# A change to a kernel

A Trainium2 kernel in raw Bass. Each change is traced through the code before it is run; then its result is given, and at the end why.

## The inputs

From the reference program:

~~~python
kernel_name = 'mk_macaron_d1_jaxref_r8_69cd41'
~~~

The reference program's inputs, by name, type and shape:

~~~text
L0_attn_hidden: float32 [8, 512, 128]
L0_attn_W_ctrl: float32 [128, 864]
L0_attn_b_ctrl: float32 [864]
L0_attn_W_block: float32 [64, 2, 2]
L0_attn_qconv_w: float32 [128, 4]
L0_attn_kconv_w: float32 [128, 4]
L0_attn_vconv_w: float32 [128, 4]
L0_attn_rms_m_w: float32 [8]
L0_attn_rms_v_w: float32 [128]
L0_attn_W_out: float32 [256, 128]
L0_attn_b_out: float32 [128]
L0_ffn_router_w: float32 [8, 128]
L0_ffn_gate_w: float32 [8, 512, 128]
L0_ffn_up_w: float32 [8, 512, 128]
L0_ffn_down_w: float32 [8, 128, 512]
~~~

## The kernel

This version passes the check below. Parts that the changes do not touch are left out, as marked.

~~~python
from contextlib import ExitStack
import numpy as np
import concourse.bass as bass
from concourse import mybir
P = 128
B, S, D = 8, 512, 128
H, HD, KT = 16, 8, 4
E, I = 8, 512
CH = I // P
NB = S // P
TILES = NB * B
TOP_K = 2
TOK = TILES * P
SLOT_TILES = TOK * TOP_K // P + E
R = 8
GATHER_LOOPS = SLOT_TILES // R
ADD_TILES = R // TOP_K
ADD_LOOPS = TILES // ADD_TILES
OH = 8
NPAIR = D // 2
BB = B // 2
C_UG, C_ANG, C_CAND, C_Q, C_K, C_V, C_A, C_BE, C_OG, C_END = np.cumsum(
    [0, D, D // 2, D, D, D, D, H, H, D]).tolist()
PAIR_ROWS = 5
HEAD_ROWS = 3 * HD + 2
FIRST = PAIR_ROWS * NPAIR + D
SECOND = HEAD_ROWS * H
QKV = 3 * D
CK = 4
NC = P // CK
PARTS = (0, 14, 24, NC)
PART = 14
READS = CK * (len(PARTS) - 1)
SEG = 8
NG = P // SEG
L_BU = 0
L_BC = L_BU + 2
L_BANG = L_BC + 2
L_WB = L_BANG + 1
L_RMSV = L_WB + 4
L_RMSM = L_RMSV + 2
L_BOG = L_RMSM + 1
L_BOUT = L_BOG + D
L_ID = L_BOUT + D
L_PAIR = L_ID + P
L_IOTA = L_PAIR + 2
L_TOK = L_IOTA + P
L_TRI = L_TOK + TILES
L_TAPS = L_TRI + P
L_END = L_TAPS + P
LN_EPS, RMS_EPS, NORM_EPS = 1e-5, 1e-6, 1e-12
TWO_PI = 2 * np.pi
TWO_PI_HI = 6.28125
TWO_PI_LO = TWO_PI - TWO_PI_HI
ROUND = 1.5 * 2 ** 23
PI_DOWN = 3.1415925
VEC_DOWN = 2.0 ** -20
VEC_CUT = 1e23
VEC_OVER = 2.0 ** 128 * VEC_DOWN ** 2
SCORE_FLOOR = -87.0
ALU = mybir.AluOpType
ACT = mybir.ActivationFunctionType
F32 = mybir.dt.float32
U32 = mybir.dt.uint32
I32 = mybir.dt.int32
AX = mybir.AxisListType
ds = bass.ds
RING_CREDIT = 2
ROWS_CREDIT = R
X_CREDIT, UP_CREDIT, SILU_CREDIT, H_CREDIT, TURN_CREDIT, HT_CREDIT, DOWN_CREDIT, EO_CREDIT = 1, 2, 2, 2, 2, 2, 2, 1
ARENA = 37600
STORES = 4
ROUTER_ORDER = (("T", 0), ("T", 1), ("L", 0), ("T", 2), ("L", 1), ("T", 3), ("L", 2), ("L", 3))
ROUTER_TURNS = 3 * NB
ROUTER_USES = ROUTER_TURNS + 3
BLOCK_USES = 2 + 16 + 12 + 10
RING_ROUTER1 = 0
RING_ATT = ROUTER_USES
STAGE_USES = 2 + 16 + 12
RING_ROUTER2 = RING_ATT + NB * BLOCK_USES
def over(ap, axis, n):
    a = ap.unsqueeze(axis)
    shape = list(a.shape)
    shape[axis] = n
    return a.broadcast_to(shape)
class Chain:
    def __init__(self, eng, sem):
        self.eng, self.sem, self.base, self.k, self.saved = eng, sem, 0, 0, []
    def link(self, ins):
        ins.then_inc(self.sem, 1)
        self.k += 1
        self.eng.wait_ge(self.sem, self.base + self.k)
    def restart(self):
        self.eng.sem_clear(self.sem)
        self.base, self.k = 0, 0
    def mark(self, ins):
        ins.then_inc(self.sem, 1)
        self.k += 1
        return self.k
    def reached(self, k):
        self.eng.wait_ge(self.sem, k)
    def enter(self, i, per):
        self.saved.append((self.base, self.k))
        self.base, self.k = self.base + self.k + i * per, 0
    def leave(self, rounds, per):
        assert self.k == per, (self.k, per)
        self.base, k = self.saved.pop()
        self.k = k + rounds * per
def macaron_kernel(nc, hidden, w_first, w_second, taps, tap_rows_in, bias_second, lane_consts, w_mem, w_vec, router_wt, gate_wt, up_wt, down_wt, out):
    ctx = ExitStack()
    with ctx:
        def sb(name, shape):
            return ctx.enter_context(nc.sbuf_tensor(name, shape, F32))
        def sem(name):
            return ctx.enter_context(nc.semaphore(name))
        X = sb("X", [P, TILES, D])
# ... lines 117 to 124 left out
        lc = sb("lc", [P, L_END])
# ... lines 126 to 129 left out
            def __init__(self, at):
                self.at = at
            def take(self, size):
                self.at += size
                assert self.at <= ARENA, self.at
                return arena[:, self.at - size:self.at]
# ... lines 136 to 143 left out
        eo = ffn.take(STORES * D).rearrange("p (k t) -> p k t", k=STORES)
# ... lines 145 to 147 left out
        second_tmp = ffn.take(SECOND)
        router_tmp = ffn.take(13 * TILES * E).rearrange("p (k m e) -> p k m e", k=13, e=E)
        rx = ffn.take(TILES * D).rearrange("p (n b d) -> p n b d", n=NB, d=D)
        rxT = ffn.take(2 * B * P).rearrange("p (k b t) -> p k b t", k=2, t=P)
        att = Space(0)
        region = att.take(B * C_OG)
        pair_rows = region[:, 0:PAIR_ROWS * B * NPAIR].rearrange("p (r b m) -> p r b m", b=B, m=NPAIR)
# ... lines 155 to 191 left out
        rows = run_space[:, 0:R * D].rearrange("p (r d) -> p r d", d=D)
        assert ffn.at <= att.at - SEG * 6 * BB * NG
        run = run_space.rearrange("p (l r c n) -> p l r c n", l=SEG, r=2, c=3)
# ... lines 195 to 208 left out
        order = sb("order", [P, E])
# ... lines 210 to 213 left out
        tok_w = sb("tok_w", [P, TOP_K, TILES])
        place = sb("place", [P, 3, TOP_K, TILES])
        base_tile = sb("base_tile", [P, 4, E])
        slot_of = ctx.enter_context(nc.sbuf_tensor("slot_of", [P, TOP_K, TILES], U32))
        token_of = ctx.enter_context(nc.sbuf_tensor("token_of", [P, SLOT_TILES], U32))
        ids_now = ctx.enter_context(nc.sbuf_tensor("ids_now", [P, 2, R // 2], U32))
        expert_f = sb("expert_f", [P, SLOT_TILES])
        expert_of = ctx.enter_context(nc.sbuf_tensor("expert_of", [P, SLOT_TILES], I32))
        sums = sb("sums", [P, 4, 2 * E])
        gate_ps = ctx.enter_context(nc.psum_tensor("gate_ps", [P, 2, I], F32))
        up_ps = ctx.enter_context(nc.psum_tensor("up_ps", [P, 2, I], F32))
        xt_ps = ctx.enter_context(nc.psum_tensor("xt_ps", [P, 4 * P], F32))
        eo_ps = ctx.enter_context(nc.psum_tensor("eo_ps", [P, 4 * P], F32))
        turn = ctx.enter_context(nc.psum_tensor("turn", [P, 2, 4 * P], F32))
        x_in, c_in, w_in, e_in, x_out = sem("x_in"), sem("c_in"), sem("w_in"), sem("e_in"), sem("x_out")
# ... lines 229 to 237 left out
        masks_ready, prefix_ready, onehot_ready, onehot_used, token_of_ready, slots_ready = (
            sem(n) for n in ("masks_ready", "prefix_ready", "onehot_ready", "onehot_used", "token_of_ready",
                             "slots_ready"))
        x_turned, xsT_ready, gate_ready, up_ready, silu_ready, h_ready, h_turned, hT_ready, down_done, eo_ready = (
            sem(n) for n in ("x_turned", "xsT_ready", "gate_ready", "up_ready", "silu_ready", "h_ready", "h_turned",
                             "hT_ready", "down_done", "eo_ready"))
        xn_stored = sem("xn_stored")
        r_centered, r_squared, r_var, r_std, rstd_ready, rxT_ready, rows_ready = (
            sem(n) for n in ("r_centered", "r_squared", "r_var", "r_std", "rstd_ready", "rxT_ready", "rows_ready"))
        rows_in = [sem(f"rows_in{k}") for k in range(R)]
        eo_stored = [sem(f"eo_stored{k}") for k in range(STORES)]
        rows_added, group_done = sem("rows_added"), sem("group_done")
        att_free, ctrl_ready, og_biased, gate_sig = (
            sem(n) for n in ("att_free", "ctrl_ready", "og_biased", "gate_sig"))
        ang_reduced, sines_done, sincos_ready, qk_squared, qk_ssq, qk_std, pre_done = (
# ... lines 253 to 261 left out
            sem(n) for n in ("vstd_ready", "rv_ready", "yv_ready", "y_taken", "weights_ready"))
        block = ctx.enter_context(nc.Block())
        xn_dram = nc.dram_tensor("xn_dram", [TOK, D], F32).ap()
        eo_dram = nc.dram_tensor("eo_dram", [SLOT_TILES * P, D], F32).ap()
        x_src = hidden.rearrange("b (n t) d -> t n b d", t=P)
        res = out.rearrange("b (n t) d -> t n b d", t=P)
        @block.sync
        def _(sp):
            def load_experts():
                sp.dma_start(gate_w, gate_wt).then_inc(e_in, 16)
                sp.dma_start(up_w, up_wt).then_inc(e_in, 16)
                sp.dma_start(down_w, down_wt).then_inc(e_in, 16)
            sp.dma_start(lc[:, :], lane_consts).then_inc(c_in, 16)
            sp.dma_start(rout_w[:, :], router_wt).then_inc(c_in, 16)
            for n in range(NB):
                sp.dma_start(X[:, n * B:(n + 1) * B, :], x_src[:, n]).then_inc(x_in, 16)
            load_experts()
            sp.dma_start(first_w[:, :], w_first).then_inc(w_in, 16)
            sp.dma_start(second_w[:, :, :], taps).then_inc(w_in, 16)
            sp.dma_start(second_tmp, w_second).then_inc(w_in, 16)
            sp.dma_start(tap_rows[:, :], tap_rows_in).then_inc(w_in, 16)
            sp.dma_start(second_b[:, :], bias_second).then_inc(w_in, 16)
            sp.dma_start(mem_w[:, :], w_mem).then_inc(w_in, 16)
            sp.dma_start(vec_w[:, :, :], w_vec).then_inc(w_in, 16)
            def experts(phase):
                for n in range(NB):
                    sp.wait_ge(rows_ready, NB * phase + n + 1)
                    sp.dma_start(xn_dram[n * B * P:(n + 1) * B * P, :].rearrange("(b t) d -> t b d", t=P),
                                 rx[:, n]).then_inc(xn_stored, 16)
                with sp.Fori(0, GATHER_LOOPS) as i:
                    for k in range(R):
                        sp.wait_ge(eo_ready, phase * SLOT_TILES + i * R + k + 1 + EO_CREDIT)
                        sp.dma_start(eo_dram[ds(i * (R * P) + k * P, P), :],
                                     eo[:, k % STORES, :]).then_inc(eo_stored[k % STORES], 16)
            experts(0)
            sp.wait_ge(att_free, NB + 1)
            load_experts()
            experts(1)
            for g in range(ADD_LOOPS):
                sp.wait_ge(group_done, ADD_LOOPS + g + 1)
                n, b0 = g * ADD_TILES // B, g * ADD_TILES % B
                sp.dma_start(res[:, n, b0:b0 + ADD_TILES],
                             X[:, g * ADD_TILES:(g + 1) * ADD_TILES, :]).then_inc(x_out, 16)
            sp.wait_ge(x_out, 16 * ADD_LOOPS)
        @block.tensor
        def _(pe):
            def bank(u):
                return turn[:, u % 2, :]
# ... lines 310 to 317 left out
            def router(u0, phase):
                u = u0
                for kind, n in ROUTER_ORDER:
                    if kind == "T":
                        pe.wait_ge(r_centered, NB * phase + n + 1)
                        for half in range(2):
                            pe.wait_ge(turn_free, u + 1)
                            for b in range(4):
                                last = pe.transpose(turn[:, u % 2, b * P:(b + 1) * P], rx[:, n, 4 * half + b, :],
                                                    ident)
                            last.then_inc(turned, 1)
                            u += 1
                    else:
                        pe.wait_ge(rxT_ready, 2 * (NB * phase + n + 1))
                        pe.wait_ge(turn_free, u + 1)
                        for b in range(B):
                            last = pe.matmul(turn[:, u % 2, b * E:(b + 1) * E], rxT[:, n % 2, b, :], rout_w[:, :],
                                             start=True, stop=True)
                        last.then_inc(turned, 1)
                        u += 1
                pe.wait_ge(turn_free, u + 1)
                pe.wait_ge(masks_ready, phase + 1)
                masks = router_tmp[:, 5].rearrange("p m e -> p (m e)")
                pe.matmul(turn[:, u % 2, 0:TILES * E], lc[:, L_TRI:L_TRI + P], masks, start=True, stop=True)
                pe.matmul(turn[:, u % 2, TILES * E:2 * TILES * E], ones[:, :], masks,
                          start=True, stop=True).then_inc(turned, 1)
                u += 1
                pe.wait_ge(turn_free, u + 1)
                pe.wait_ge(colsums_ready, phase + 1)
                pe.matmul(turn[:, u % 2, 0:2 * E], ones[:, :], sums[:, 0, :],
                          start=True, stop=True).then_inc(turned, 1)
                u += 1
                pe.wait_ge(turn_free, u + 1)
                groups = TOP_K * TILES // OH
                for i in range(groups):
                    pe.wait_ge(onehot_ready, phase * groups + i + 1)
                    for k in range(OH):
                        last = pe.matmul(turn[:, u % 2, 0:SLOT_TILES], onehot[:, i % 2, k, 0:P],
                                         onehot[:, i % 2, k, P:], start=i + k == 0,
                                         stop=i == groups - 1 and k == OH - 1)
                    last.then_inc(onehot_used, 1)
                pe.wait_ge(onehot_used, (phase + 1) * groups + 2)
                pe.sem_inc(turned, 1)
            def experts(phase):
                j0 = phase * SLOT_TILES
                pe.wait_ge(e_in, 48 * (phase + 1))
                pe.wait_ge(slots_ready, phase + 1)
                pe.wait_ge(turn_free, phase * (RING_ROUTER2 - RING_ROUTER1) + ROUTER_USES + RING_CREDIT)
                def turn_rows(i, k):
                    pe.wait_ge(rows_in[k % R], 16 * (phase * (GATHER_LOOPS + ADD_LOOPS) + i + k // R + 1))
                    pe.wait_ge(xsT_ready, j0 + i * R + k + X_CREDIT)
                    pe.transpose(xt_ps[:, 0:P], rows[:, k % R, :], ident).then_inc(x_turned, 1)
                def expert(i, k):
                    return pe.value_load(expert_of[0:1, ds(i * R + k, 1)], min_val=0, max_val=E - 1)
                def gate_up(i, k, e):
                    pe.wait_ge(xsT_ready, j0 + i * R + k + 1 + X_CREDIT)
                    pe.wait_ge(silu_ready, j0 + i * R + k + 1)
                    pe.matmul(gate_ps[:, k % 2, :], xsT[:, k % 2, :],
                              gate_w[:, ds(e, 1), :].rearrange("p a i -> p (a i)"),
                              start=True, stop=True).then_inc(gate_ready, 1)
                    pe.wait_ge(h_ready, j0 + i * R + k + 1)
                    pe.matmul(up_ps[:, k % 2, :], xsT[:, k % 2, :],
                              up_w[:, ds(e, 1), :].rearrange("p a i -> p (a i)"),
                              start=True, stop=True).then_inc(up_ready, 1)
                def turn_hidden(i, k):
                    pe.wait_ge(h_ready, j0 + i * R + k + 1 + H_CREDIT)
                    pe.wait_ge(hT_ready, j0 + i * R + k + 1)
                    for c in range(CH):
                        last = pe.transpose(turn[:, k % 2, c * P:(c + 1) * P], hid[:, k % 2, c * P:(c + 1) * P], ident)
                    last.then_inc(h_turned, 1)
                def down(i, k, e):
                    pe.wait_ge(hT_ready, j0 + i * R + k + 1 + HT_CREDIT)
                    pe.wait_ge(eo_ready, j0 + i * R + k + EO_CREDIT)
                    for c in range(CH):
                        last = pe.matmul(eo_ps[:, 0:D], hT[:, k % 2, c * P:(c + 1) * P],
                                         down_w[:, ds(e, 1), c, :].rearrange("p a d -> p (a d)"),
                                         start=(c == 0), stop=(c == CH - 1))
                    last.then_inc(down_done, 1)
                turn_rows(0, 0)
                turn_rows(0, 1)
                gate_up(0, 0, expert(0, 0))
                def body(i, first=False, last=False):
                    e_next = expert(i, 1)
                    for k in range(R):
                        if not last or k + 2 < R:
                            turn_rows(i, k + 2)
                        if not last or k + 1 < R:
                            gate_up(i, k + 1, e_next)
                        turn_hidden(i, k)
                        if k == 0:
                            e_before = None if first else expert(i, -1)
                            e_now = expert(i, 0)
                        e_then = expert(i, k + 2) if k + 2 < R or (k + 2 == R and not last) else e_next
                        if not (first and k == 0):
                            down(i, k - 1, e_before)
                        e_before, e_now, e_next = e_now, e_next, e_then
                    if last:
                        down(i, R - 1, e_before)
                body(0, first=True)
                with pe.Fori(1, GATHER_LOOPS - 1) as i:
                    body(i)
                body(GATHER_LOOPS - 1, last=True)
                pe.wait_ge(hT_ready, j0 + SLOT_TILES + HT_CREDIT)
# ... lines 421 to 446 left out
                def heads(r):
                    return head_rows[:, r].rearrange("p b h -> p (b h)")
                def pairs(r, bb):
                    return pair_rows[:, r, 2 * bb:2 * bb + 2, :].rearrange("p b m -> p (b m)")
# ... lines 451 to 507 left out
            def attention():
                pe.wait_ge(weights_ready, 1)
                stage(0, RING_ATT)
                with pe.Fori(0, NB - 1) as n:
                    stage(n + 1, RING_ATT + STAGE_USES + n * BLOCK_USES)
                    project(n, RING_ATT + 2 * STAGE_USES + n * BLOCK_USES)
                project(NB - 1, RING_ATT + STAGE_USES + (NB - 1) * BLOCK_USES)
# ... lines 515 to 522 left out
        def _(act):
# ... lines 524 to 529 left out
            def router(u0, phase):
                u = u0
                for kind, n in ROUTER_ORDER:
                    if kind == "T":
                        act.wait_ge(r_centered, NB * phase + n + 1)
                        if n >= 2:
                            act.wait_ge(r_var, NB * phase + n - 1)
                        act.activation(rsq[:, n % 2], rx[:, n], ACT.Square).then_inc(r_squared, 1)
                        for half in range(2):
                            act.wait_ge(turned, u + 1)
                            act.activation(rxT[:, n % 2, 4 * half:4 * half + 4, :],
                                           turn[:, u % 2, :].rearrange("p (b t) -> p b t", t=P),
                                           ACT.Copy).then_inc(rxT_ready, 1)
                            act.wait_ge(rxT_ready, 2 * (NB * phase + n) + half + 1)
                            act.sem_inc(turn_free, 1)
                            u += 1
                    else:
                        act.wait_ge(turned, u + 1)
                        act.activation(router_tmp[:, 0, n * B:(n + 1) * B, :],
                                       turn[:, u % 2, 0:B * E].rearrange("p (b e) -> p b e", e=E),
                                       ACT.Copy).then_inc(turn_free, 1)
                        u += 1
                act.wait_ge(r_var, NB * (phase + 1))
                act.activation(rstats[:, 3, :], rstats[:, 2, :], ACT.Sqrt, bias=eps_ln,
                               scale=1.0 / D).then_inc(r_std, 1)
                act.wait_ge(shifted, phase + 1)
                act.activation(router_tmp[:, 2], router_tmp[:, 1], ACT.Exp).then_inc(exps_ready, 1)
                act.wait_ge(turned, u + 1)
                act.activation(router_tmp[:, 8:10].rearrange("p k m e -> p (k m e)"), turn[:, u % 2, :],
                               ACT.Copy).then_inc(turn_free, 1)
                act.wait_ge(turned, u + 2)
                act.activation(sums[:, 1, :], turn[:, (u + 1) % 2, 0:2 * E], ACT.Copy).then_inc(turn_free, 1)
                act.wait_ge(turned, u + 3)
                act.activation(token_of[:, :], turn[:, u % 2, 0:SLOT_TILES], ACT.Copy).then_inc(token_of_ready, 1)
                act.wait_ge(token_of_ready, phase + 1)
                act.sem_inc(turn_free, 1)
            def experts(phase):
                j0 = phase * SLOT_TILES
                def gate_silu(i, k):
                    act.wait_ge(gate_ready, j0 + i * R + k + 1)
                    act.wait_ge(h_ready, j0 + i * R + k + 1)
                    act.activation(silu[:, k % 2, :], gate_ps[:, k % 2, :], ACT.Silu).then_inc(silu_ready, 1)
                def copy_hidden(i, k):
                    act.wait_ge(h_turned, j0 + i * R + k + 1 + TURN_CREDIT)
                    act.wait_ge(down_done, j0 + i * R + k + 1)
                    act.activation(hT[:, k % 2, :], turn[:, k % 2, :], ACT.Copy).then_inc(hT_ready, 1)
                def body(i, last=False):
                    for k in range(R):
                        if not last or k + 1 < R:
                            gate_silu(i, k + 1)
                        copy_hidden(i, k)
                gate_silu(0, 0)
                with act.Fori(0, GATHER_LOOPS - 1) as i:
                    body(i)
                body(GATHER_LOOPS - 1, last=True)
            def src(par, u, k0, k1):
                return turn[:, (par + u) % 2, k0 * P:k1 * P]
# ... lines 587 to 716 left out
            def attention():
                stage(0, RING_ATT, first=True)
                sines(0, first=True)
                with act.Fori(0, NB - 1) as n:
                    prepare(n)
                    stage(n + 1, RING_ATT + STAGE_USES + n * BLOCK_USES)
                    rotation_out(n, RING_ATT + 2 * STAGE_USES + n * BLOCK_USES)
                    sines(n + 1)
                    memory_out(n, RING_ATT + 2 * STAGE_USES + n * BLOCK_USES)
                prepare(NB - 1)
                rotation_out(NB - 1, RING_ATT + STAGE_USES + (NB - 1) * BLOCK_USES)
                memory_out(NB - 1, RING_ATT + STAGE_USES + (NB - 1) * BLOCK_USES)
# ... lines 729 to 737 left out
        def _(dve):
            chain = Chain(dve, dve_step)
            link = chain.link
            def layernorm(layer, x_block):
                link(dve.tensor_reduce(stats[:, 0, :], x_block, AX.X, ALU.add))
                link(dve.tensor_scalar(stats[:, 2, :], stats[:, 0, :], 1.0 / D, None, ALU.mult))
                dve.tensor_tensor(xn[:, :, :], x_block, over(stats[:, 2, :], 2, D), ALU.subtract).then_inc(centered, 1)
                dve.wait_ge(squared, layer + 1)
                dve.tensor_reduce(stats[:, 0, :], sq, AX.X, ALU.add).then_inc(var_ready, 1)
                dve.wait_ge(std_ready, layer + 1)
                link(dve.reciprocal(stats[:, 3, :], stats[:, 1, :]))
                dve.tensor_tensor(xn[:, :, :], xn[:, :, :], over(stats[:, 3, :], 2, D), ALU.mult).then_inc(xn_ready, 1)
            def router(u0, phase):
# ... lines 751 to 768 left out
                def per_tile(a):
                    return over(a, 2, E)
# ... lines 771 to 825 left out
                link(dve.tensor_scalar(tile, tile, ROUND, None, ALU.add))
                link(dve.tensor_scalar(tile, tile, ROUND, None, ALU.subtract))
                link(dve.scalar_tensor_tensor(row, tile, -float(P), num, ALU.mult, ALU.add))
                dve.tensor_copy(slot_of[:, :, :], num)
                tiles = lc[:, L_IOTA:L_IOTA + SLOT_TILES]
                for i in range(TOP_K * TILES // OH):
                    c, m = i * OH // TILES, i * OH % TILES
                    dve.wait_ge(onehot_used, phase * TOP_K * TILES // OH + i + 1)
                    dve.tensor_tensor(onehot[:, i % 2, :, 0:P], over(lc[:, L_IOTA:L_IOTA + P], 1, OH),
                                      over(row[:, c, m:m + OH], 2, P), ALU.is_equal)
                    for k in range(OH):
                        last = dve.tensor_scalar(onehot[:, i % 2, k, P:], tiles, tile[:, c, m + k:m + k + 1],
                                                 lc[:, L_TOK + m + k:L_TOK + m + k + 1], ALU.is_equal, ALU.mult)
                    last.then_inc(onehot_ready, 1)
                link(dve.tensor_scalar(expert_f[:, :], tiles, first[:, 1:2], None, ALU.is_ge))
                for e in range(2, E):
                    link(dve.scalar_tensor_tensor(expert_f[:, :], tiles, first[:, e:e + 1], expert_f[:, :],
                                                  ALU.is_ge, ALU.add))
                dve.tensor_copy(expert_of[:, :], expert_f[:, :]).then_inc(slots_ready, 1)
            def experts(phase):
                j0 = phase * SLOT_TILES
                def copy_rows(i, k):
                    dve.wait_ge(x_turned, j0 + i * R + k + 1 + ROWS_CREDIT)
                    dve.wait_ge(up_ready, j0 + i * R + k + 1)
                    dve.tensor_copy(xsT[:, k % 2, :], xt_ps[:, 0:P]).then_inc(xsT_ready, 1)
                def hidden_product(i, k):
                    dve.wait_ge(silu_ready, j0 + i * R + k + 1 + SILU_CREDIT)
                    dve.wait_ge(up_ready, j0 + i * R + k + 1 + UP_CREDIT)
                    dve.wait_ge(h_turned, j0 + i * R + k + 1)
                    dve.tensor_tensor(hid[:, k % 2, :], silu[:, k % 2, :], up_ps[:, k % 2, :],
                                      ALU.mult).then_inc(h_ready, 1)
                def copy_out(i, k):
                    dve.wait_ge(down_done, j0 + i * R + k + 1 + DOWN_CREDIT)
                    dve.wait_ge(eo_stored[k % STORES], 16 * ((j0 + i * R + k) // STORES + 1)
                                if isinstance(i, int) else i * (16 * R // STORES) + 16 * ((j0 + k) // STORES + 1))
                    dve.tensor_copy(eo[:, k % STORES, :], eo_ps[:, 0:D]).then_inc(eo_ready, 1)
                def body(i, first=False, last=False):
                    for k in range(R):
                        if not last or k + 2 < R:
                            copy_rows(i, k + 2)
                        if not last or k + 1 < R:
                            hidden_product(i, k + 1)
                        if not (first and k == 0):
                            copy_out(i, k - 1)
                    if last:
                        copy_out(i, R - 1)
                copy_rows(0, 0)
                copy_rows(0, 1)
                hidden_product(0, 0)
                body(0, first=True)
                with dve.Fori(1, GATHER_LOOPS - 1) as i:
                    body(i)
                body(GATHER_LOOPS - 1, last=True)
            def combine(phase, lo, hi):
                per = TOP_K
                with dve.Fori(lo, hi) as i:
                    chain.enter(i - lo, per)
                    for k in range(R):
                        c, t = k // ADD_TILES, k % ADD_TILES
                        dve.wait_ge(rows_in[k], 16 * (phase * (GATHER_LOOPS + ADD_LOOPS) + GATHER_LOOPS + i + 1))
                        x = X[:, ds(i * ADD_TILES + t, 1), :].rearrange("p a d -> p (a d)")
                        last = dve.scalar_tensor_tensor(x, rows[:, k, :], tok_w[:, c, ds(i * ADD_TILES + t, 1)], x,
                                                        ALU.mult, ALU.add)
                        if t == ADD_TILES - 1:
                            link(last)
                            dve.sem_inc(rows_added, ADD_TILES)
                    dve.sem_inc(group_done, 1)
                chain.leave(hi - lo, per)
            def block_layernorm(n):
                layernorm(n, X[:, ds(n * B, B), :])
            def by_step(a):
                if len(a.shape) == 2:
                    return a.rearrange("p (c r) -> p c r", r=CK)
                return a.rearrange("p (c r) x -> p c r x", r=CK)
# ... lines 900 to 924 left out
                def wide(a):
                    return over(a, 2, HD)
# ... lines 927 to 971 left out
            def angles(n, first=False):
                if not first:
                    dve.wait_ge(pairs_used, n)
                dve.wait_ge(ang_in, n + 1)
                link(dve.tensor_scalar(cos_a, ang, 1.0 / TWO_PI, ROUND, ALU.mult, ALU.add))
                link(dve.tensor_scalar(cos_a, cos_a, ROUND, None, ALU.subtract))
                link(dve.scalar_tensor_tensor(ang, cos_a, -TWO_PI_HI, ang, ALU.mult, ALU.add))
                link(dve.scalar_tensor_tensor(ang, cos_a, -TWO_PI_LO, ang, ALU.mult, ALU.add))
                link(dve.tensor_scalar(ang, ang, PI_DOWN, -PI_DOWN, ALU.min, ALU.max))
                link(dve.scalar_tensor_tensor(cos_a, ang, -1.0, ang, ALU.mult, ALU.min))
                dve.tensor_scalar(cos_a, cos_a, np.pi / 2, None, ALU.add).then_inc(ang_reduced, 1)
# ... lines 983 to 988 left out
            SUM_AT = (20, 22, 24, 26, 27, 28, 29, 30)
# ... lines 990 to 992 left out
                def addend(c):
                    return dve.tensor_copy(pred[:, c % 2, :, :, HD], z_c[:, c, :, HD:])
# ... lines 995 to 1044 left out
                link(dve.tensor_tensor(xb, xb, ym, ALU.add))
                dve.sem_inc(att_free, 1)
            def attention():
                combine(0, 0, B // ADD_TILES)
                block_layernorm(0)
                combine(0, B // ADD_TILES, ADD_LOOPS)
                angles(0, first=True)
                with dve.Fori(0, NB - 1) as n:
                    chain.restart()
                    before_recurrence(n)
                    block_layernorm(n + 1)
                    recurrence(n)
                    rotation_norms(n)
                    angles(n + 1)
                    after_recurrence(n, RING_ATT + 2 * STAGE_USES + n * BLOCK_USES)
                chain.restart()
                before_recurrence(NB - 1)
                recurrence(NB - 1)
                rotation_norms(NB - 1)
                after_recurrence(NB - 1, RING_ATT + STAGE_USES + (NB - 1) * BLOCK_USES)
# ... lines 1065 to 1075 left out
            dve.sem_inc(consts_ready, 1)
            dve.sem_inc(turn_free, RING_CREDIT)
            dve.sem_inc(x_turned, ROWS_CREDIT)
            dve.sem_inc(rows_added, ROWS_CREDIT)
            dve.sem_inc(xsT_ready, X_CREDIT)
            dve.sem_inc(up_ready, UP_CREDIT)
            dve.sem_inc(silu_ready, SILU_CREDIT)
# ... lines 1083 to 1085 left out
            dve.sem_inc(down_done, DOWN_CREDIT)
            dve.sem_inc(eo_ready, EO_CREDIT)
            dve.sem_inc(onehot_used, 2)
            for k in range(STORES):
                dve.sem_inc(eo_stored[k], 16)
            dve.wait_ge(x_in, 16 * NB)
            router(RING_ROUTER1, 0)
            dve.sem_inc(att_free, 1)
            experts(0)
            attention()
            router(RING_ROUTER2, 1)
            experts(1)
            combine(1, 0, ADD_LOOPS)
        @block.gpsimd
        def _(pool):
            chain = Chain(pool, pool_step)
# ... lines 1102 to 1108 left out
                    pool.tensor_tensor(rx[:, n], rx[:, n], over(rstats[:, 3, n * B:(n + 1) * B], 2, D),
                                       ALU.mult).then_inc(rows_ready, 1)
            def gathers(phase):
                loops0 = phase * (GATHER_LOOPS + ADD_LOOPS)
                pool.wait_ge(token_of_ready, phase + 1)
                pool.wait_ge(xn_stored, 16 * NB * (phase + 1))
                if phase:
                    pool.wait_ge(rows_added, R * ADD_LOOPS * phase + ROWS_CREDIT)
                def fetch(i, half, first, table, src, free, free0, before=True):
                    ks = range(half * R // 2, (half + 1) * R // 2)
                    if before:
                        for k in ks:
                            pool.wait_ge(rows_in[k], 16 * (loops0 + first + i))
                            pool.nop(nofuse=True)
                    link(pool.tensor_copy(ids_now[:, half, :], table))
                    pool.nop(nofuse=True)
                    for k in ks:
                        pool.wait_ge(free, free0 + i * R + k + 1)
                        pool.nop(nofuse=True)
                        pool.indirect_dma_start(
                            out=rows[:, k, :], out_offset=None, in_=src,
                            in_offset=bass.IndirectOffsetOnAxis(ap=ids_now[:, half, k % (R // 2):k % (R // 2) + 1],
                                                                axis=0),
                        ).then_inc(rows_in[k], 16)
                for half in range(2):
                    fetch(0, half, 0, token_of[:, half * R // 2:(half + 1) * R // 2], xn_dram, x_turned,
                          phase * SLOT_TILES, before=False)
                with pool.Fori(1, GATHER_LOOPS) as i:
                    chain.enter(i - 1, 2)
                    for half in range(2):
                        fetch(i, half, 0, token_of[:, ds(i * R + half * (R // 2), R // 2)], xn_dram, x_turned,
                              phase * SLOT_TILES)
                chain.leave(GATHER_LOOPS - 1, 2)
                for k in range(STORES):
                    pool.wait_ge(eo_stored[k], 16 * (SLOT_TILES // STORES * (phase + 1) + 1))
                with pool.Fori(0, ADD_LOOPS) as i:
                    chain.enter(i, TOP_K)
                    for c in range(TOP_K):
                        fetch(i, c, GATHER_LOOPS, slot_of[:, c, ds(i * ADD_TILES, ADD_TILES)], eo_dram, rows_added,
                              phase * R * ADD_LOOPS)
                chain.leave(ADD_LOOPS, TOP_K)
            def rotation(n):
                chain.restart()
                pool.wait_ge(sincos_ready, n + 1)
# ... lines 1153 to 1166 left out
                A = rot.rearrange("p r c n (g l) -> p l r c (n g)", l=SEG)
# ... lines 1168 to 1239 left out
                                          ALU.mult)
            last.then_inc(weights_ready, 1)
            gathers(0)
            pool.wait_ge(rows_added, R * ADD_LOOPS + ROWS_CREDIT)
            with pool.Fori(0, NB) as n:
                rotation(n)
                read_terms(n)
            normalise(1)
            gathers(1)
def lane_constants(x):
    bc = x["L0_attn_b_ctrl"]
    lc = np.zeros((P, L_END), np.float32)
    lanes_bp = lambda a: np.tile(a, (2, 1))
# ... lines 1253 to 1257 left out
    lc[:, L_RMSM] = np.tile(x["L0_attn_rms_m_w"], H)
    lc[:, L_BOG:L_BOUT] = bc[C_OG:C_END]
    lc[:, L_BOUT:L_ID] = x["L0_attn_b_out"]
    lc[:, L_ID:L_PAIR] = np.eye(P, dtype=np.float32)
    lc[:, L_PAIR:L_IOTA] = np.repeat(np.eye(2, dtype=np.float32), NPAIR, axis=0)
    lc[:, L_IOTA:L_TOK] = np.arange(P)
    lc[:, L_TOK:L_TRI] = np.arange(TOK).reshape(TILES, P).T
    lc[:, L_TRI:L_TAPS] = np.triu(np.ones((P, P), np.float32), 1)
    lc[0:KT, L_TAPS:L_END] = np.arange(KT)[:, None] + np.arange(P)[None, :] >= KT - 1
    return lc
# ... lines 1268 to 1272 left out
def kernel(**inputs):
# ... lines 1274 to 1302 left out
    args = [nc.dram_tensor(k, v.shape, F32, kind="ExternalInput").ap() for k, v in arrays.items()]
    out = nc.dram_tensor("out", (B, S, D), F32, kind="ExternalOutput").ap()
# ... lines 1305 to 1308 left out
~~~

## The check

Each version is built for the chip and then run in the instruction-level simulator with its race detector on. The run must end, and the outputs must be finite and agree with the reference within bounds. A version can fail by a data race, a semaphore race, a deadlock, NaN or inf, wrong values, a read of memory that it has not written, or a refusal by the build. The simulator fills memory that was never written with NaN and refuses most reads of bytes that still belong to an earlier tile.

## Change 1, to the kernel above

~~~diff
--- before.py
+++ after.py
@@ -14,8 +14,6 @@
 SLOT_TILES = TOK * TOP_K // P + E
 R = 8
 GATHER_LOOPS = SLOT_TILES // R
-ADD_TILES = R // TOP_K
-ADD_LOOPS = TILES // ADD_TILES
 OH = 8
 NPAIR = D // 2
 BB = B // 2
@@ -45,7 +43,7 @@
 L_PAIR = L_ID + P
 L_IOTA = L_PAIR + 2
 L_TOK = L_IOTA + P
-L_TRI = L_TOK + TILES
+L_TRI = L_TOK + TOP_K * TILES
 L_TAPS = L_TRI + P
 L_END = L_TAPS + P
 LN_EPS, RMS_EPS, NORM_EPS = 1e-5, 1e-6, 1e-12
@@ -148,6 +146,7 @@
         second_tmp = ffn.take(SECOND)
         router_tmp = ffn.take(13 * TILES * E).rearrange("p (k m e) -> p k m e", k=13, e=E)
         rx = ffn.take(TILES * D).rearrange("p (n b d) -> p n b d", n=NB, d=D)
+        ys = rx.rearrange("p (k c) b d -> p k c (b d)", k=2)
         rxT = ffn.take(2 * B * P).rearrange("p (k b t) -> p k b t", k=2, t=P)
         att = Space(0)
         region = att.take(B * C_OG)
@@ -214,8 +213,10 @@
         tok_w = sb("tok_w", [P, TOP_K, TILES])
         place = sb("place", [P, 3, TOP_K, TILES])
         base_tile = sb("base_tile", [P, 4, E])
-        slot_of = ctx.enter_context(nc.sbuf_tensor("slot_of", [P, TOP_K, TILES], U32))
+        dest_f = sb("dest_f", [P, 2, SLOT_TILES])
+        dest_of = ctx.enter_context(nc.sbuf_tensor("dest_of", [P, SLOT_TILES], U32))
         token_of = ctx.enter_context(nc.sbuf_tensor("token_of", [P, SLOT_TILES], U32))
+        ids_out = ctx.enter_context(nc.sbuf_tensor("ids_out", [P, 2, R // 2], U32))
         ids_now = ctx.enter_context(nc.sbuf_tensor("ids_now", [P, 2, R // 2], U32))
         expert_f = sb("expert_f", [P, SLOT_TILES])
         expert_of = ctx.enter_context(nc.sbuf_tensor("expert_of", [P, SLOT_TILES], I32))
@@ -246,7 +247,9 @@
             sem(n) for n in ("r_centered", "r_squared", "r_var", "r_std", "rstd_ready", "rxT_ready", "rows_ready"))
         rows_in = [sem(f"rows_in{k}") for k in range(R)]
         eo_stored = [sem(f"eo_stored{k}") for k in range(STORES)]
-        rows_added, group_done = sem("rows_added"), sem("group_done")
+        block_added = sem("block_added")
+        y_in = [sem(f"y_in{k}") for k in range(2)]
+        dest_ready = sem("dest_ready")
         att_free, ctrl_ready, og_biased, gate_sig = (
             sem(n) for n in ("att_free", "ctrl_ready", "og_biased", "gate_sig"))
         ang_reduced, sines_done, sincos_ready, qk_squared, qk_ssq, qk_std, pre_done = (
@@ -262,7 +265,7 @@
             sem(n) for n in ("vstd_ready", "rv_ready", "yv_ready", "y_taken", "weights_ready"))
         block = ctx.enter_context(nc.Block())
         xn_dram = nc.dram_tensor("xn_dram", [TOK, D], F32).ap()
-        eo_dram = nc.dram_tensor("eo_dram", [SLOT_TILES * P, D], F32).ap()
+        y_dram = nc.dram_tensor("y_dram", [1 + TOP_K * TOK, D], F32).ap()
         x_src = hidden.rearrange("b (n t) d -> t n b d", t=P)
         res = out.rearrange("b (n t) d -> t n b d", t=P)
         @block.sync
@@ -288,21 +291,28 @@
                     sp.wait_ge(rows_ready, NB * phase + n + 1)
                     sp.dma_start(xn_dram[n * B * P:(n + 1) * B * P, :].rearrange("(b t) d -> t b d", t=P),
                                  rx[:, n]).then_inc(xn_stored, 16)
-                with sp.Fori(0, GATHER_LOOPS) as i:
-                    for k in range(R):
-                        sp.wait_ge(eo_ready, phase * SLOT_TILES + i * R + k + 1 + EO_CREDIT)
-                        sp.dma_start(eo_dram[ds(i * (R * P) + k * P, P), :],
-                                     eo[:, k % STORES, :]).then_inc(eo_stored[k % STORES], 16)
+                for k in range(STORES):
+                    sp.wait_ge(eo_stored[k], 16 * (SLOT_TILES // STORES * (phase + 1)))
+                for n in range(NB):
+                    if n >= 2:
+                        sp.wait_ge(block_added, NB * phase + n - 1)
+                        if phase:
+                            store_block(n - 2)
+                    for c in range(TOP_K):
+                        r0 = 1 + c * TOK + n * B * P
+                        sp.dma_start(ys[:, n % 2, c].rearrange("p (b d) -> p b d", d=D),
+                                     y_dram[r0:r0 + B * P, :].rearrange("(b t) d -> t b d", t=P)).then_inc(
+                                         y_in[n % 2], 16)
+            def store_block(n):
+                sp.dma_start(res[:, n], X[:, n * B:(n + 1) * B, :]).then_inc(x_out, 16)
             experts(0)
             sp.wait_ge(att_free, NB + 1)
             load_experts()
             experts(1)
-            for g in range(ADD_LOOPS):
-                sp.wait_ge(group_done, ADD_LOOPS + g + 1)
-                n, b0 = g * ADD_TILES // B, g * ADD_TILES % B
-                sp.dma_start(res[:, n, b0:b0 + ADD_TILES],
-                             X[:, g * ADD_TILES:(g + 1) * ADD_TILES, :]).then_inc(x_out, 16)
-            sp.wait_ge(x_out, 16 * ADD_LOOPS)
+            for n in range(NB - 2, NB):
+                sp.wait_ge(block_added, NB + n + 1)
+                store_block(n)
+            sp.wait_ge(x_out, 16 * NB)
         @block.tensor
         def _(pe):
             def bank(u):
@@ -364,7 +374,7 @@
                 pe.wait_ge(slots_ready, phase + 1)
                 pe.wait_ge(turn_free, phase * (RING_ROUTER2 - RING_ROUTER1) + ROUTER_USES + RING_CREDIT)
                 def turn_rows(i, k):
-                    pe.wait_ge(rows_in[k % R], 16 * (phase * (GATHER_LOOPS + ADD_LOOPS) + i + k // R + 1))
+                    pe.wait_ge(rows_in[k % R], 16 * (phase * GATHER_LOOPS + i + k // R + 1))
                     pe.wait_ge(xsT_ready, j0 + i * R + k + X_CREDIT)
                     pe.transpose(xt_ps[:, 0:P], rows[:, k % R, :], ident).then_inc(x_turned, 1)
                 def expert(i, k):
@@ -560,8 +570,8 @@
                 act.wait_ge(turned, u + 2)
                 act.activation(sums[:, 1, :], turn[:, (u + 1) % 2, 0:2 * E], ACT.Copy).then_inc(turn_free, 1)
                 act.wait_ge(turned, u + 3)
-                act.activation(token_of[:, :], turn[:, u % 2, 0:SLOT_TILES], ACT.Copy).then_inc(token_of_ready, 1)
-                act.wait_ge(token_of_ready, phase + 1)
+                act.activation(dest_f[:, 0, :], turn[:, u % 2, 0:SLOT_TILES], ACT.Copy).then_inc(dest_ready, 1)
+                act.wait_ge(dest_ready, phase + 1)
                 act.sem_inc(turn_free, 1)
             def experts(phase):
                 j0 = phase * SLOT_TILES
@@ -826,7 +836,6 @@
                 link(dve.tensor_scalar(tile, tile, ROUND, None, ALU.add))
                 link(dve.tensor_scalar(tile, tile, ROUND, None, ALU.subtract))
                 link(dve.scalar_tensor_tensor(row, tile, -float(P), num, ALU.mult, ALU.add))
-                dve.tensor_copy(slot_of[:, :, :], num)
                 tiles = lc[:, L_IOTA:L_IOTA + SLOT_TILES]
                 for i in range(TOP_K * TILES // OH):
                     c, m = i * OH // TILES, i * OH % TILES
@@ -835,13 +844,19 @@
                                       over(row[:, c, m:m + OH], 2, P), ALU.is_equal)
                     for k in range(OH):
                         last = dve.tensor_scalar(onehot[:, i % 2, k, P:], tiles, tile[:, c, m + k:m + k + 1],
-                                                 lc[:, L_TOK + m + k:L_TOK + m + k + 1], ALU.is_equal, ALU.mult)
+                                                 lc[:, L_TOK + i * OH + k:L_TOK + i * OH + k + 1], ALU.is_equal, ALU.mult)
                     last.then_inc(onehot_ready, 1)
                 link(dve.tensor_scalar(expert_f[:, :], tiles, first[:, 1:2], None, ALU.is_ge))
                 for e in range(2, E):
                     link(dve.scalar_tensor_tensor(expert_f[:, :], tiles, first[:, e:e + 1], expert_f[:, :],
                                                   ALU.is_ge, ALU.add))
                 dve.tensor_copy(expert_of[:, :], expert_f[:, :]).then_inc(slots_ready, 1)
+                dve.wait_ge(dest_ready, phase + 1)
+                dest, token = dest_f[:, 0, :], dest_f[:, 1, :]
+                dve.tensor_copy(dest_of[:, :], dest)
+                link(dve.tensor_scalar(token, dest, TOK + 0.5, -float(TOK), ALU.is_gt, ALU.mult))
+                link(dve.scalar_tensor_tensor(token, dest, -1.0, token, ALU.add, ALU.add))
+                dve.tensor_scalar(token_of[:, :], token, 0.0, None, ALU.max).then_inc(token_of_ready, 1)
             def experts(phase):
                 j0 = phase * SLOT_TILES
                 def copy_rows(i, k):
@@ -856,8 +871,10 @@
                                       ALU.mult).then_inc(h_ready, 1)
                 def copy_out(i, k):
                     dve.wait_ge(down_done, j0 + i * R + k + 1 + DOWN_CREDIT)
-                    dve.wait_ge(eo_stored[k % STORES], 16 * ((j0 + i * R + k) // STORES + 1)
-                                if isinstance(i, int) else i * (16 * R // STORES) + 16 * ((j0 + k) // STORES + 1))
+                    if not isinstance(i, int):
+                        dve.wait_ge(eo_stored[k % STORES], i * (16 * R // STORES) + 16 * ((j0 + k) // STORES))
+                    elif j0 + i * R + k >= STORES:
+                        dve.wait_ge(eo_stored[k % STORES], 16 * ((j0 + i * R + k) // STORES))
                     dve.tensor_copy(eo[:, k % STORES, :], eo_ps[:, 0:D]).then_inc(eo_ready, 1)
                 def body(i, first=False, last=False):
                     for k in range(R):
@@ -876,21 +893,16 @@
                 with dve.Fori(1, GATHER_LOOPS - 1) as i:
                     body(i)
                 body(GATHER_LOOPS - 1, last=True)
-            def combine(phase, lo, hi):
-                per = TOP_K
-                with dve.Fori(lo, hi) as i:
-                    chain.enter(i - lo, per)
-                    for k in range(R):
-                        c, t = k // ADD_TILES, k % ADD_TILES
-                        dve.wait_ge(rows_in[k], 16 * (phase * (GATHER_LOOPS + ADD_LOOPS) + GATHER_LOOPS + i + 1))
-                        x = X[:, ds(i * ADD_TILES + t, 1), :].rearrange("p a d -> p (a d)")
-                        last = dve.scalar_tensor_tensor(x, rows[:, k, :], tok_w[:, c, ds(i * ADD_TILES + t, 1)], x,
-                                                        ALU.mult, ALU.add)
-                        if t == ADD_TILES - 1:
-                            link(last)
-                            dve.sem_inc(rows_added, ADD_TILES)
-                    dve.sem_inc(group_done, 1)
-                chain.leave(hi - lo, per)
+            def combine(phase, n):
+                dve.wait_ge(y_in[n % 2], 16 * TOP_K * (phase * NB // 2 + n // 2 + 1))
+                for c in range(TOP_K):
+                    y = ys[:, n % 2, c].rearrange("p (b d) -> p b d", d=D)
+                    last = dve.tensor_tensor(y, y, over(tok_w[:, c, n * B:(n + 1) * B], 2, D), ALU.mult)
+                link(last)
+                x = X[:, n * B:(n + 1) * B, :]
+                for c in range(TOP_K):
+                    link(dve.tensor_tensor(x, x, ys[:, n % 2, c].rearrange("p (b d) -> p b d", d=D), ALU.add))
+                dve.sem_inc(block_added, 1)
             def block_layernorm(n):
                 layernorm(n, X[:, ds(n * B, B), :])
             def by_step(a):
@@ -1045,9 +1057,10 @@
                 link(dve.tensor_tensor(xb, xb, ym, ALU.add))
                 dve.sem_inc(att_free, 1)
             def attention():
-                combine(0, 0, B // ADD_TILES)
+                combine(0, 0)
                 block_layernorm(0)
-                combine(0, B // ADD_TILES, ADD_LOOPS)
+                for n in range(1, NB):
+                    combine(0, n)
                 angles(0, first=True)
                 with dve.Fori(0, NB - 1) as n:
                     chain.restart()
@@ -1076,7 +1089,6 @@
             dve.sem_inc(consts_ready, 1)
             dve.sem_inc(turn_free, RING_CREDIT)
             dve.sem_inc(x_turned, ROWS_CREDIT)
-            dve.sem_inc(rows_added, ROWS_CREDIT)
             dve.sem_inc(xsT_ready, X_CREDIT)
             dve.sem_inc(up_ready, UP_CREDIT)
             dve.sem_inc(silu_ready, SILU_CREDIT)
@@ -1086,8 +1098,6 @@
             dve.sem_inc(down_done, DOWN_CREDIT)
             dve.sem_inc(eo_ready, EO_CREDIT)
             dve.sem_inc(onehot_used, 2)
-            for k in range(STORES):
-                dve.sem_inc(eo_stored[k], 16)
             dve.wait_ge(x_in, 16 * NB)
             router(RING_ROUTER1, 0)
             dve.sem_inc(att_free, 1)
@@ -1095,7 +1105,8 @@
             attention()
             router(RING_ROUTER2, 1)
             experts(1)
-            combine(1, 0, ADD_LOOPS)
+            for n in range(NB):
+                combine(1, n)
         @block.gpsimd
         def _(pool):
             chain = Chain(pool, pool_step)
@@ -1109,44 +1120,52 @@
                     pool.tensor_tensor(rx[:, n], rx[:, n], over(rstats[:, 3, n * B:(n + 1) * B], 2, D),
                                        ALU.mult).then_inc(rows_ready, 1)
             def gathers(phase):
-                loops0 = phase * (GATHER_LOOPS + ADD_LOOPS)
+                loops0 = phase * GATHER_LOOPS
                 pool.wait_ge(token_of_ready, phase + 1)
                 pool.wait_ge(xn_stored, 16 * NB * (phase + 1))
-                if phase:
-                    pool.wait_ge(rows_added, R * ADD_LOOPS * phase + ROWS_CREDIT)
-                def fetch(i, half, first, table, src, free, free0, before=True):
+                def fetch(i, half, before=True):
                     ks = range(half * R // 2, (half + 1) * R // 2)
                     if before:
                         for k in ks:
-                            pool.wait_ge(rows_in[k], 16 * (loops0 + first + i))
+                            pool.wait_ge(rows_in[k], 16 * (loops0 + i))
                             pool.nop(nofuse=True)
-                    link(pool.tensor_copy(ids_now[:, half, :], table))
+                    link(pool.tensor_copy(ids_now[:, half, :], token_of[:, ds(i * R + half * (R // 2), R // 2)]))
                     pool.nop(nofuse=True)
                     for k in ks:
-                        pool.wait_ge(free, free0 + i * R + k + 1)
+                        pool.wait_ge(x_turned, phase * SLOT_TILES + i * R + k + 1)
                         pool.nop(nofuse=True)
                         pool.indirect_dma_start(
-                            out=rows[:, k, :], out_offset=None, in_=src,
+                            out=rows[:, k, :], out_offset=None, in_=xn_dram,
                             in_offset=bass.IndirectOffsetOnAxis(ap=ids_now[:, half, k % (R // 2):k % (R // 2) + 1],
                                                                 axis=0),
                         ).then_inc(rows_in[k], 16)
-                for half in range(2):
-                    fetch(0, half, 0, token_of[:, half * R // 2:(half + 1) * R // 2], xn_dram, x_turned,
-                          phase * SLOT_TILES, before=False)
-                with pool.Fori(1, GATHER_LOOPS) as i:
-                    chain.enter(i - 1, 2)
+                def put(i, half):
+                    if not (phase == 0 and half == 0 and isinstance(i, int) and i == 0):
+                        for k in range(STORES):
+                            pool.wait_ge(eo_stored[k], 16 * (phase * SLOT_TILES // STORES + i * 2 + half))
+                            pool.nop(nofuse=True)
+                    link(pool.tensor_copy(ids_out[:, half, :], dest_of[:, ds(i * R + half * (R // 2), R // 2)]))
+                    pool.nop(nofuse=True)
+                    for k in range(STORES):
+                        pool.wait_ge(eo_ready, phase * SLOT_TILES + i * R + half * (R // 2) + k + 1 + EO_CREDIT)
+                        pool.nop(nofuse=True)
+                        pool.indirect_dma_start(
+                            out=y_dram, out_offset=bass.IndirectOffsetOnAxis(ap=ids_out[:, half, k:k + 1], axis=0),
+                            in_=eo[:, k, :], in_offset=None,
+                        ).then_inc(eo_stored[k], 16)
+                for half in range(2):
+                    fetch(0, half, before=False)
+                for half in range(2):
+                    fetch(1, half)
+                    put(0, half)
+                with pool.Fori(2, GATHER_LOOPS) as i:
+                    chain.enter(i - 2, 4)
                     for half in range(2):
-                        fetch(i, half, 0, token_of[:, ds(i * R + half * (R // 2), R // 2)], xn_dram, x_turned,
-                              phase * SLOT_TILES)
-                chain.leave(GATHER_LOOPS - 1, 2)
-                for k in range(STORES):
-                    pool.wait_ge(eo_stored[k], 16 * (SLOT_TILES // STORES * (phase + 1) + 1))
-                with pool.Fori(0, ADD_LOOPS) as i:
-                    chain.enter(i, TOP_K)
-                    for c in range(TOP_K):
-                        fetch(i, c, GATHER_LOOPS, slot_of[:, c, ds(i * ADD_TILES, ADD_TILES)], eo_dram, rows_added,
-                              phase * R * ADD_LOOPS)
-                chain.leave(ADD_LOOPS, TOP_K)
+                        fetch(i, half)
+                        put(i - 1, half)
+                chain.leave(GATHER_LOOPS - 2, 4)
+                for half in range(2):
+                    put(GATHER_LOOPS - 1, half)
             def rotation(n):
                 chain.restart()
                 pool.wait_ge(sincos_ready, n + 1)
@@ -1240,7 +1259,6 @@
                                           ALU.mult)
             last.then_inc(weights_ready, 1)
             gathers(0)
-            pool.wait_ge(rows_added, R * ADD_LOOPS + ROWS_CREDIT)
             with pool.Fori(0, NB) as n:
                 rotation(n)
                 read_terms(n)
@@ -1261,7 +1279,7 @@
     lc[:, L_ID:L_PAIR] = np.eye(P, dtype=np.float32)
     lc[:, L_PAIR:L_IOTA] = np.repeat(np.eye(2, dtype=np.float32), NPAIR, axis=0)
     lc[:, L_IOTA:L_TOK] = np.arange(P)
-    lc[:, L_TOK:L_TRI] = np.arange(TOK).reshape(TILES, P).T
+    lc[:, L_TOK:L_TRI] = 1 + np.arange(TOP_K * TOK).reshape(TOP_K * TILES, P).T
     lc[:, L_TRI:L_TAPS] = np.triu(np.ones((P, P), np.float32), 1)
     lc[0:KT, L_TAPS:L_END] = np.arange(KT)[:, None] + np.arange(P)[None, :] >= KT - 1
     return lc
~~~

### Trace

1. The hunks in order. Sizes: TILES 32, TOK 4096, SLOT_TILES 72, GATHER_LOOPS 9, R 8, STORES 4, NB 4.
 - ADD_TILES and ADD_LOOPS go; L_TOK widens from 32 to 64 columns.
 - `ys` becomes a second view of `rx`.
 - `slot_of` goes; `dest_f`, `dest_of` and `ids_out` come.
 - `rows_added` and `group_done` go; `block_added`, `y_in[2]` and `dest_ready` come.
 - `eo_dram` becomes `y_dram`, 8193 rows.
 - SP drops its eo stores, loads y blocks into `ys`, and stores results by block.
 - PE's `rows_in` targets lose ADD_LOOPS.
 - ACT copies the routing sum to `dest_f[:, 0]`.
 - DVE derives `dest_of` and `token_of`; `copy_out` waits lose a credit; `combine` is rewritten.
 - Pool gathers and now scatters through `put`; its `rows_added` waits go.
 - The host table becomes 1 + assignment number.

2. Are the indices right? For i = 0, 3, 4, 7, `c, m` are (0,0), (0,24), (1,0), (1,24), so column `i*OH+k` equals c*32+m+k. The value is 1 + c*4096 + tile*128 + p. SP reads `r0 = 1 + c*TOK + n*B*P` with row b*128+t, the same formula. The maximum, 8192, lies inside 8193 rows.

3. Is `token_of` right? Dest 1 gives 0; 4096 gives 4095; 4097 gives 4097-1-4096 = 0; 8192 gives 4095. A pad has dest 0, gives -1, and `ALU.max` with 0.0 makes it 0. Both intermediate writes of `token` are linked. All operands are SBUF operands on VectorE. `dest_of` has no increment of its own, but the later `tensor_scalar` on the same FIFO engine raises `token_of_ready`, which Pool awaits; the linked instructions between them are also waited for.

4. Does moving `token_of_ready` form a cycle? DVE finishes its onehots, PE raises `turned`, ACT raises `dest_ready`, DVE continues. ACT needs nothing from DVE after the onehots there, and PE's expert phase waits on Pool's rows only afterwards. No cycle.

5. Can `copy_out` overwrite an unsent row block? Tile t waits for 16*(t//4) on its slot. Tiles 0 to 3 of phase 0 need nothing. Tile 4 needs 16, tile 7 as `(1,-1)` gives 32 + 16*(-1) = 16, tile 71 needs 272, tile 72 needs 288. The next scatter on that semaphore requires this tile's `eo_ready`, so the wait is met by one set of increments.

6. Does Pool's new order deadlock? `fetch(0)` loads tiles 0 to 7. `fetch(1,0)` needs tiles 0 to 3 turned. `put(0,0)` needs tiles 0 to 3 out; DVE copies tile 3 at step 4 after `copy_rows` of tile 6, which is loaded. `fetch(1,1)` needs tile 7 turned, at PE step 5, after down of tile 3. `put(0,1)` needs tile 7 out, at DVE step 8, after `copy_rows` of tile 10, issued by `fetch(1,0)`; its slot 3 was freed by `put(0,0)`. A middle trip i=4: `fetch(4,0)` needs tile 27 turned while `put(2,1)` has freed slots for tiles 24 to 27; the pattern repeats. The last puts take tiles 64 to 71 with all rows present.

7. Is `ids_out` safe? `put(i,half)` waits for all four semaphores at 16*(18*phase + 2i + half), exactly the number of earlier puts. `put(0,1)` waits for 16, `put(8,1)` for 272, and phase 1's first for 288. The chain has four links per trip, matching `chain.enter(i - 2, 4)`, so the assertion in `leave` holds.

8. Do scatters collide in `y_dram`? Real destinations are distinct. The 1024 pads all name row 0. Puts are serialised by step 7, but the four DMAs of one put are unordered, and tail tiles made only of pads write row 0 together. The Trainium skill's DMA page warns that repeated destination indices leave one writer's data, and that same-queue DMAs are not ordered in completion. For values this is harmless: no SP read starts below row 1. As a write-write overlap it is real; whether the detector resolves indirect rows, or reports these writes, the printed code does not settle. This stays an open risk.

9. Are y rows written before reading? SP waits for 16*18*(phase+1) on each `eo_stored`, so all 72 tiles have landed, and all 8192 assignments with them. Phase 1 scatters follow `token_of_ready`, which DVE raises after consuming phase 0's `y_in`. Ordered.

10. Is `rx` free for `ys`? PE's transposes and Pool's products preceded the gathers; the SP reads ended because Pool waited for `xn_stored` at 64. Blocks 0 and 1 take all four quarters; block 2 waits `block_added` 1, block 3 waits 2; phase 1 waits 5 and 6. `y_in` targets are 32, 64, then 96, 128, each a full total of two DMAs.

11. Does attention overlap `ys`? `att = Space(0)` shares the arena with `ffn`, and `combine(0, n)` for n of 1 to 3 runs after `block_layernorm(0)`, when ACT's stage(0) can start. The old rows were in `run_space`, kept above `ffn` by the assertion. Region covers columns 0 to 5887. `rx` comes after eo, SECOND and a 3328-column router space; the exact offset and the destinations of `stage` and of the square pass are left out. Visible work beyond that stage, `sines` and `rotation`, waits on angles, which follow all combines. The overlap cannot be shown from the printed lines.

12. Is `combine` itself sound? The first product is earlier than the linked `last`, which is the second, on the FIFO engine; each add is linked. `block_added` follows the waited link, so SP's store reads settled X. SP's final wait 16*NB matches four stores.

13. Do the removed Pool waits matter? The last put waited for tile 71's `eo_ready`, so every `rows` read by PE is finished before rotation writes that space. In phase 1 `token_of_ready` follows the whole recurrence.

14. Space grows by under 1 KiB per partition and semaphores by two; small. Register expressions such as `(i-1)*2` extend forms already present.

15. No certain fault was found. The riskiest new access is the scatter into row 0, ordered between puts by the four `eo_stored` waits but not inside one; next is `ys` under the unseen stage. The forecast is a pass, with a data race as the main alternative.

Verdict before the run: it passes the check (chance of passing: 66 in 100).

### Result

The version failed with a data race.

~~~text
RaceCondition: Single-core race (core 0)
WRITE(y_dram) without proper synchronization with prior op WRITE(y_dram) that updates eo_stored0 to 288, but this WRITE only waited on eo_stored0 >= 272. Both are SDMA packets (numbered per (queue, engine) ring, over the whole run, in the order their producers registered them): prior is packets on SWDGE queue 0 (qPoolDynamic) engines 0,1,2,3,4,5,6,7,8,9,10,11,12,13,14,15 (#140 on engine 0); current is packets on SWDGE queue 0 (qPoolDynamic) engines 0,1,2,3,4,5,6,7,8,9,10,11,12,13,14,15 (#141 on engine 0): the two DMAs spray these bytes over their engines differently (or the simulator does not  [cut]
Prior Instruction I-7927 :  PL DMACopy out=[dt.float32@y_dram_set:[[128, 8193], [1, 128]]] in=[dt.float32@arena_set+15616:[[37600, 128], [1, 128]], dt.uint32@ids_out_set+4:[[8, 128], [1, 1]], R[Pool_last_index_7925]] queue=qPoolDynamic mode=Copy oob_is_err=True cce_op=AluOpType.bypass single_packet=False ant_dge_precooked=False  update:S[eo_stored0]+=16
Current Instruction I-7932 :  PL DMACopy out=[dt.float32@y_dram_set:[[128, 8193], [1, 128]]] in=[dt.float32@arena_set+15744:[[37600, 128], [1, 128]], dt.uint32@ids_out_set+5:[[8, 128], [1, 1]], R[Pool_last_index_7930]] queue=qPoolDynamic mode=Copy oob_is_err=True cce_op=AluOpType.bypass single_packet=False ant_dge_precooked=False  update:S[eo_stored1]+=16
~~~

## Trying a fix

Step 8 found this fault. `eo_stored0` at 288 is phase 0's eighteenth put, 16*18, and the current write waited for 272. `I-7927` and `I-7932` read `ids_out` columns 4 and 5, so they send tiles 68 and 69, whose pads all name row 0 of `y_dram`. A repair must give pads of one put separate rows.

~~~diff
--- before.py
+++ after.py
@@ -44,5 +44,5 @@
 L_IOTA = L_PAIR + 2
 L_TOK = L_IOTA + P
-L_TRI = L_TOK + TOP_K * TILES
+L_TRI = L_TOK + TOP_K * TILES + R // 2
 L_TAPS = L_TRI + P
 L_END = L_TAPS + P
@@ -266,5 +266,5 @@
         block = ctx.enter_context(nc.Block())
         xn_dram = nc.dram_tensor("xn_dram", [TOK, D], F32).ap()
-        y_dram = nc.dram_tensor("y_dram", [1 + TOP_K * TOK, D], F32).ap()
+        y_dram = nc.dram_tensor("y_dram", [1 + TOP_K * TOK + STORES * P, D], F32).ap()
         x_src = hidden.rearrange("b (n t) d -> t n b d", t=P)
         res = out.rearrange("b (n t) d -> t n b d", t=P)
@@ -854,5 +854,10 @@
                 dve.wait_ge(dest_ready, phase + 1)
                 dest, token = dest_f[:, 0, :], dest_f[:, 1, :]
-                dve.tensor_copy(dest_of[:, :], dest)
+                spare = lc[:, L_TOK + TOP_K * TILES:L_TRI]
+                link(dve.scalar_tensor_tensor(token.rearrange("p (m k) -> p m k", k=STORES),
+                                              dest.rearrange("p (m k) -> p m k", k=STORES), 0.0,
+                                              over(spare, 1, SLOT_TILES // STORES), ALU.is_equal, ALU.mult))
+                link(dve.tensor_tensor(token, dest, token, ALU.add))
+                link(dve.tensor_copy(dest_of[:, :], token))
                 link(dve.tensor_scalar(token, dest, TOK + 0.5, -float(TOK), ALU.is_gt, ALU.mult))
                 link(dve.scalar_tensor_tensor(token, dest, -1.0, token, ALU.add, ALU.add))
@@ -1280,5 +1285,5 @@
     lc[:, L_PAIR:L_IOTA] = np.repeat(np.eye(2, dtype=np.float32), NPAIR, axis=0)
     lc[:, L_IOTA:L_TOK] = np.arange(P)
-    lc[:, L_TOK:L_TRI] = 1 + np.arange(TOP_K * TOK).reshape(TOP_K * TILES, P).T
+    lc[:, L_TOK:L_TRI] = 1 + np.arange((L_TRI - L_TOK) * P).reshape(L_TRI - L_TOK, P).T
     lc[:, L_TRI:L_TAPS] = np.triu(np.ones((P, P), np.float32), 1)
     lc[0:KT, L_TAPS:L_END] = np.arange(KT)[:, None] + np.arange(P)[None, :] >= KT - 1
~~~

Four more table columns hold 8193 + k*128 + p, so the pads of one put take rows 8193 to 8704 of 8705, each once. Successive puts reuse them only after all four `eo_stored` waits. `token_of` still comes from the unchanged `dest`. `lc` grows by 16 bytes per partition, and three links are added outside any loop. The main risk is what the early stop hid: `ys` may overlap attention space in left-out lines. Chance of passing: 70 in 100.

The patched version passed the check.

The run confirms that separate rows for the pads of one put remove the race; the patched version was not run on a chip. The patch cures the fault and keeps the four scatters unordered. It also ends repeats of a row inside one DMA, and it leaves row 0 unused. "A repair must give pads of one put separate rows" is too strong: a wait on each earlier scatter's full completion would order them too.

## Why change 1 failed

The deciding rule comes from the Trainium skill's DMA page: sharing a queue does not order one DMA's write before another DMA's write of the same bytes; a wait on the earlier one's full completion does. Two unordered writes of one row are a race, even where nobody reads it.

Before the change SP stored each tile, pads included, to its own 128 rows of `eo_dram`, so no two stores of a phase could meet.

On a chip the result should survive (not run), because loads start at `r0 = 1 + c*TOK + n*B*P` and never read row 0. Only the checker objects.

The trace in hindsight. Step 8 found the place, then left the matter as "an open risk", and step 15 said "No certain fault was found". That was the error. The check names a data race as a failure, so harmless values did not close it.

The collision could be counted, if each expert's assignments fill consecutive tiles from its start. The printed comparisons of `tiles` with `first` suggest this, but the lines that compute the starts are left out. The 8192 assignments are 64 full tiles' worth, and the pads in at most eight part-filled ends, at most 127 each, sum to a multiple of 128 and so to at most 7*128; at most 71 tiles are used. At 71, all eight experts end part-filled, so tile 70 has pads and tile 71 is all pad. At 70 or fewer, tiles 70 and 71 are both all pad. The put of tiles 68 to 71 therefore always holds two writers of row 0.

Step 7 gave the right number, 272, but proved order only between puts. That order is enough in the patched version, where the pads of one put no longer share a row.

To carry over. When a scatter sends padding to a shared dummy row, count which DMAs can be in flight together and whether two must hold padding. A row that nobody reads still makes a write-write race for the checker unless each scatter waits for the previous one's full completion, or scatters in flight together pad to separate rows.
